# A change to a kernel

A Trainium2 kernel in raw Bass. Each change is traced through the code before it is run; then its result is given, and at the end why.

## The inputs

From the reference program:

~~~python
kernel_name = 'mk_gnn_preln_d4_gnn_r8_c9e156'
~~~

The reference program's inputs, by name, type and shape:

~~~text
x: float32 [6250, 64]
src: int32 [206250]
dst: int32 [206250]
edge_attr_8: float32 [206250, 8]
edge_type_16: int32 [206250]
edge_weight: float32 [206250]
L0_gnn_basis_msg_wt: float32 [64, 64, 16]
L0_gnn_basis_msg_bias: float32 [64, 16]
L0_gnn_basis_self_wt: float32 [64, 64, 16]
L0_gnn_basis_self_bias: float32 [64, 16]
L0_gnn_lin_comb: float32 [1, 16]
L1_gnn_weight: float32 [16, 64, 64]
L3_gnn_W_src: float32 [64, 64]
L3_gnn_b_src: float32 [64]
L3_gnn_W_tgt: float32 [64, 64]
L3_gnn_b_tgt: float32 [64]
L3_gnn_W_edge: float32 [64, 8]
L3_gnn_b_edge: float32 [64]
L3_gnn_W1: float32 [64, 192]
L3_gnn_b1: float32 [64]
L3_gnn_W2: float32 [32, 64]
L3_gnn_b2: float32 [32]
L3_gnn_W3: float32 [1, 32]
L3_gnn_b3: float32 [1]
~~~

## The kernel

This version passes the check below. Parts that the changes do not touch are left out, as marked.

~~~python
from contextlib import ExitStack
import concourse.bass as bass
from concourse import mybir
F32 = mybir.dt.float32
I32 = mybir.dt.int32
I16 = mybir.dt.int16
ALU = mybir.AluOpType
ACT = mybir.ActivationFunctionType
AX = mybir.AxisListType
P = 128
LN_EPS = 1e-5
L2_EPS = 1e-12
NEG_SLOPE = 0.01
G = 8
R = 4
def gnn_kernel(nc, x, src, dst, edge_attr, etype, eweight, msg_wt, msg_b, self_wt, self_b, lin, rel_w,
               W_src, b_src, W_tgt, b_tgt, W_edge, b_edge, W1, b1, W2, b2, W3, b3, out):
    N, D = x.shape
    E = src.shape[0]
    EA = edge_attr.shape[1]
    NREL = rel_w.shape[0]
    NBASE = msg_wt.shape[2]
    H2 = W2.shape[0]
    NODE_BLOCKS = -(-N // P)
    BG = 4
    NJ = -(-NODE_BLOCKS // BG)
    NB = NJ * BG
    NP = NB * P
    TILES = -(-E // P)
    assert NJ % 2 == 1 and NJ >= 5
    NC = -(-(TILES + NODE_BLOCKS - 1) // P)
    STEPS = NC * P
    assert STEPS % (G * R) == 0 and D == 64 and G * EA == 64 and H2 == 32
    NG = STEPS // G
    PAD_DST = NODE_BLOCKS * P - 1
    assert PAD_DST >= N
    DA = D + 1
# ... lines 38 to 43 stand in the diff
    EDGE = 2
    with ExitStack() as ctx:
        def sb(name, shape, dt=F32):
            return ctx.enter_context(nc.sbuf_tensor(name, shape, dt))
        def sem(name):
# ... lines 49 to 56 left out
        tab0 = dram("tab0", (NP, D))
# ... lines 58 to 61 left out
        X = sb("X", [P, NB * D])
        H = sb("H", [P, NB * DA])
        TMP = sb("TMP", [P, NB * D])
        AG = sb("AG", [P, NB * D])
        Xv = X[:].rearrange("p (b f) -> p b f", f=D)
        Hv = H[:].rearrange("p (b f) -> p b f", f=DA)[:, :, 0:D]
        Hone = H[:].rearrange("p (b f) -> p b f", f=DA)[:, :, D:DA]
        TMPv = TMP[:].rearrange("p (b f) -> p b f", f=D)
        AGv = AG[:].rearrange("p (b f) -> p b f", f=D)
        s1 = sb("s1", [P, NB])
        s2 = sb("s2", [P, NB])
        s3 = sb("s3", [P, NB])
        srcT = sb("srcT", [P, STEPS], I32)
        rowT = sb("rowT", [P, STEPS], I32)
        relT = sb("relT", [P, STEPS])
        wT = sb("wT", [P, STEPS])
        blkR = sb("blkR", [1, STEPS], I32)
        idx = sb("idx", [P, R, G], I32)
        gat = sb("gat", [P, R, G * 2 * D])
        S = sb("S", [P, 2, G, P])
        ST = sb("ST", [P, 2, G, P])
# ... lines 83 to 93 left out
        TO = sb("TO", [P, BG * NREL * D])
        HS = sb("HS", [P, 2, BG * DA])
# ... lines 96 to 101 left out
        ident = sb("ident", [P, P])
        stepN = sb("stepN", [P, NC])
        lower = sb("lower", [P, P])
        linB = sb("linB", [DA, NBASE])
        W0 = sb("W0", [DA, 2 * D])
# ... lines 107 to 116 left out
        W3t = sb("W3t", [2 * H2, 2])
        W4 = sb("W4", [DA, 4 * D])
        We = sb("We", [EA, D])
        Web = sb("Web", [G * EA, G, D])
        b1c = sb("b1c", [P, 1])
# ... lines 122 to 134 stand in the diff
        start = sb("start", [P, NC])
        q = sb("q", [P, NC])
        tot = sb("tot", [P, 1])
        tile_i = sb("tile_i", [P, NC], I32)
        tcol = sb("tcol", [P, 2], I32)
        nblk = sb("nblk", [P, 1])
        blkf = sb("blkf", [P, 1])
        blki = sb("blki", [P, 1], I32)
        fld = gat[:, 2, 0:4 * P]
        fld16 = gat[:, 2, 4 * P:5 * P].bitcast(I16).rearrange("p (t e) -> p t e", t=2)
        eo = gat[:, 3, :]
        ps = [ctx.enter_context(nc.psum_tensor(f"ps{i}", [P, 512], F32)) for i in range(8)]
# ... lines 147 to 153 stand in the diff
        gather_ok = [sem(f"gather_ok{r}") for r in range(R)]
        scat_ok = [sem(f"scat_ok{h}") for h in range(2)]
        rows_in = [sem(f"rows_in{r}") for r in range(R)]
        attr_in = [sem(f"attr_in{r}") for r in range(R)]
        tab_out = [sem(f"tab_out{h}") for h in range(2)]
# ... lines 159 to 161 left out
        s_ = sems
# ... lines 163 to 170 left out
        def wait(eng, semaphore, value):
            if not isinstance(value, int) or value > 0:
                eng.wait_ge(semaphore, value)
        def turns(eng, n, body):
            body(0)
            with eng.Fori(1, n - 1) as i:
                body(i)
            body(n - 1)
        def column_turns(eng, body):
            body(0, 0)
            with eng.Fori(0, (NC - 3) // 2) as i:
                for h in range(2):
                    body(i * 2 + (h + 1), 1 - h)
            body(NC - 2, 1)
            body(NC - 1, 0)
        @block.sync
        def _(sp):
# ... lines 188 to 193 left out
            for half, (wt, bias) in enumerate(((msg_wt, msg_b), (self_wt, self_b))):
                wv = srcT if half == 0 else rowT
                sp.dma_start(wv[0:D, 0:D * NBASE].bitcast(F32), wt.rearrange("i o b -> i (o b)")).then_inc(s_["w_in"], 16)
                sp.dma_start(wv[D:DA, 0:D * NBASE].bitcast(F32), bias.rearrange("(u o) b -> u (o b)", u=1)).then_inc(s_["w_in"], 16)
            sp.dma_start(linB[:], lin.to_broadcast([DA, NBASE])).then_inc(s_["w_in"], 16)
            sp.dma_start(WR[:].rearrange("i (r o) -> i r o", r=NREL), rel_w.rearrange("r i o -> i r o")).then_inc(s_["rel_in"], 16)
# ... lines 200 to 210 left out
            sp.dma_start(attrs[0:TF, :], flat[0:TF * P * EA].rearrange("(t j) -> t j", j=P * EA)).then_inc(s_["rec_out"], 16)
            sp.dma_start(attrs[TF:TF + 1, 0:EREST], flat[TF * P * EA:E * EA].rearrange("(u j) -> u j", u=1)).then_inc(s_["rec_out"], 16)
            zeros = pre[:].rearrange("p h f -> p (h f)").bitcast(I32)
            sp.dma_start(attrs[TF:TF + 1, EREST:P * EA], zeros[0:1, 0:P * EA - EREST]).then_inc(s_["rec_out"], 16)
            sp.dma_start(attrs[TF + 1:STEPS, :], zeros[0:STEPS - TF - 1, 0:P * EA]).then_inc(s_["rec_out"], 16)
            sp.wait_ge(s_["src_rows"], 1)
            for f, b in enumerate((srcI, dstI, wI, tyI)):
                sp.dma_start(rec_d.rearrange("(p c) j -> p c j", c=NC)[:, :, f * P:(f + 1) * P],
                             b.rearrange("p (c j) -> p c j", j=P)).then_inc(s_["rec_out"], 16)
            sp.wait_ge(s_["tiles_ok"], 1)
            sp.dma_start(start_d.rearrange("(p c) -> p c", c=NC), start[:]).then_inc(s_["start_out"], 16)
            sp.dma_start(rec_d.rearrange("(p c) j -> p c j", c=NC)[:, :, RW - 1:RW], q[:].bitcast(I32).rearrange("p (c u) -> p c u", u=1),
# ... lines 223 to 228 stand in the diff
                sp.dma_start(src_d[bass.ds(c * P, P), :], fld16[:, 0, :]).then_inc(s_["stair_out"], 16)
                sp.dma_start(blk_d[bass.ds(c * P, P)].rearrange("(p u) -> p u", u=1), blki[:]).then_inc(s_["stair_out"], 16)
                sp.wait_ge(s_["stair_e"], c + 1)
                sp.dma_start(attr_s[bass.ds(c * (P // G), P // G), :, :].rearrange("g p m -> p g m"),
                             eo.rearrange("p (g m) -> p g m", m=G * EA)).then_inc(s_["attr_out"], 16)
            sp.wait_ge(s_["stair_out"], 48 * NC)
            sp.wait_ge(s_["attr_out"], 16 * NC)
            sp.dma_start(blkR[:], blk_d.rearrange("(u s) -> u s", u=1)).then_inc(s_["blk_in"], 16)
            for k in range(G):
# ... lines 238 to 256 stand in the diff
                    sp.wait_ge(s_["mm_ok"], R + 1 + (m * NT + t) * ((NG - 2 * R) // (NH * NT)))
                    sp.dma_start(acc_d[m][t].rearrange("(p u b) f -> p u (b f)", p=P, u=PZ),
                                 pre[:, 0, 0:ACC_ROWS * D // (P * PZ)].rearrange("p (v w) -> p v w", v=1).to_broadcast([P, PZ, ACC_ROWS * D // (P * PZ)])).then_inc(s_["tabs_zero"], 16)
            tables(1, tab1, NREL * D)
            for m in range(NH):
                sp.wait_ge(s_["hop_go"], 2 * m + 1)
                def rows(i):
                    for r in range(R):
                        g = i * R + r
                        wait(sp, s_["hop_M"], m * NG + g - R + 1)
                        for t, tab in enumerate((rel_d, src_d)):
                            sp.dma_start(raw[:, r, t, :], tab[bass.ds(g * G, G), :].rearrange("(u k) e -> u (k e)", u=1)
                                         .to_broadcast([P, G * P])).then_inc(rows_in[r], 16)
# ... lines 270 to 272 left out
                sp.wait_ge(s_["hop_go"], 2 * m + 2)
                for t in range(NT):
                    if t >= 2:
                        sp.wait_ge(s_["sum_mv"], m * NT + t - 1)
# ... lines 277 to 279 left out
            sp.wait_ge(s_["proj_mv"], 3 * NJ * BG)
# ... lines 281 to 296 left out
        def _(pool):
            pool.iota(iotaI[:], [[1, P]], base=0, channel_multiplier=0).then_inc(s_["pool_const"], 1)
            pool.iota(iotaPi[:], [[0, 1]], base=0, channel_multiplier=1).then_inc(s_["pool_const"], 1)
            pool.memset(ident[:], 0.0).then_inc(s_["pool_const"], 1)
            pool.memset(lower[:], 1.0).then_inc(s_["pool_const"], 1)
# ... lines 302 to 306 left out
            pool.iota(tile_i[:], [[P, NC]], base=0, channel_multiplier=1).then_inc(s_["pool_const"], 1)
            pool.wait_ge(s_["rec_out"], 16 * 9)
            def records(c, h):
                pool.wait_ge(s_["tcol_ok"], c + 1)
                if not isinstance(c, int):
                    pool.sem_inc(s_["gathers_begun"], 1)
                pool.indirect_dma_start(rec_buf[h][:, 0:RW].bitcast(I32), None, rec_d,
                                        bass.IndirectOffsetOnAxis(ap=tcol[:, h:h + 1], axis=0)).then_inc(stair_g[h], 16)
            column_turns(pool, records)
            def gathers(n, table, width):
                with pool.Fori(0, NG // R) as i:
                    for r in range(R):
                        pool.wait_ge(s_["idx_ok"], i * R + n * NG + r + 1)
                        pool.sem_inc(s_["gathers_begun"], 1)
                        for k in range(G):
                            pool.indirect_dma_start(gat[:, r, k * width:(k + 1) * width], None, table,
                                                    bass.IndirectOffsetOnAxis(ap=idx[:, r, k:k + 1], axis=0)).then_inc(gather_ok[r], 16)
            for h in range(2):
                pool.wait_ge(tab_out[h], 16 * NJ)
            gathers(0, tab0, D)
            for h in range(2):
                pool.wait_ge(tab_out[h], 32 * NJ)
            gathers(1, tab1.rearrange("n (r f) -> (n r) f", f=D), D)
            pool.wait_ge(s_["tabs_zero"], 16 * NH * NT)
            for m in range(NH):
                def scatters(i):
                    for r in range(R):
                        g = i * R + r
                        pool.wait_ge(s_["rows_ok"], m * NG + g + 1)
                        if not isinstance(g, int):
                            pool.sem_inc(s_["gathers_begun"], 1)
                        for k in range(G):
                            if k % (G // 2) == 0:
                                h = k // (G // 2)
                                wait(pool, scat_ok[h], (m * NG + g) * 16 * (G // 2))
                                if not isinstance(g, int):
                                    pool.sem_inc(s_["gathers_begun"], 1)
                            pool.indirect_dma_start(acc_d[m][k], bass.IndirectOffsetOnAxis(ap=idx[:, r, k:k + 1], axis=0),
                                                    gat[:, r, k * D:(k + 1) * D], None, compute_op=ALU.add).then_inc(scat_ok[k // (G // 2)], 16)
                turns(pool, NG // R, scatters)
            for h in range(2):
                pool.wait_ge(tab_out[h], 48 * NJ)
# ... lines 349 to 358 stand in the diff
            act.copy(W3t[:], ps[1][0:2 * H2, P:P + 2]).then_inc(s_["mlp_Tc"], 2)
            act.wait_ge(s_["mlp_mm"], 1)
            act.wait_ge(s_["zero_ok"], 2)
# ... lines 362 to 376 stand in the diff
                    act.wait_ge(s_["hT_ps"], n * NJ + j + 1)
                    wait(act, s_["proj_ps"], (n * NJ + j - 1) * BG)
                    act.copy(HT[:, q, :], ps[q][0:DA, :]).then_inc(s_["ht_ok"], 1)
                def move(j):
                    for b in range(BG):
# ... lines 382 to 416 stand in the diff
                        g = i * R + r
                        act.wait_ge(s_["sum_ps"], m * NG + g + 1)
                        for h in range(2):
                            wait(act, scat_ok[h], (m * NG + g - R + 1) * 16 * (G // 2))
# ... lines 421 to 429 stand in the diff
            def attr_turn(g, h):
                act.wait_ge(s_["aT_ps"], g + 1)
                act.copy(attrT[:, h, :], ps[5 * h][0:G * EA, 0:P]).then_inc(s_["aT_ok"], 1)
            def edges(i):
                for r in range(R):
                    g = i * R + r
                    if not (isinstance(g, int) and g >= NG - 2):
# ... lines 437 to 444 left out
                    act.wait_ge(s_["mm_ok"], g + (EDGE * NG + R))
                    act.copy(idx[:, q, :], srcT[:, bass.ds((g + (R - 1)) * G, G)]).then_inc(s_["idx_ok"], 1)
# ... lines 447 to 450 left out
        def _(pe):
            pe.wait_ge(s_["const_ok"], 1)
            pe.sem_inc(s_["mm_ok"], R)
            pe.wait_ge(s_["mlp_in"], 16 * 16)
            for k in range(4):
                pe.transpose(ps[0][0:D, k * D:(k + 1) * D], W1n[:, min(k, 2) * D:min(k, 2) * D + D], ident[0:D, 0:D])
            pe.transpose(ps[1][:, 0:2 * H2], W2n[:], ident[0:2 * H2, 0:2 * H2])
            pe.transpose(ps[1][0:2 * H2, P:P + 2], W3n[:], ident[0:2, 0:2])
            pe.transpose(ps[2][0:DA, 0:D], As[:], ident[0:D, 0:D])
            pe.transpose(ps[2][0:DA, 2 * D:3 * D], At[:], ident[0:D, 0:D]).then_inc(s_["mlp_T"], 1)
            pe.wait_ge(s_["mlp_Tc"], 3)
            pe.matmul(ps[2][0:DA, D:2 * D], As[:], W1t[:, 0:D], start=True, stop=True)
            pe.matmul(ps[2][0:DA, 3 * D:4 * D], At[:], W1t[:, D:2 * D], start=True, stop=True)
# ... lines 464 to 481 stand in the diff
                    wait(pe, s_["ht_ok"], n * NJ + j - 1)
                    for b in range(BG):
                        ins = pe.transpose(ps[q][0:DA, b * P:(b + 1) * P], HS[:, q, b * DA:(b + 1) * DA], ident[:])
                    ins.then_inc(s_["hT_ps"], 1)
                def products(j, q):
                    pe.wait_ge(s_["ht_ok"], n * NJ + j + 1)
# ... lines 488 to 495 stand in the diff
                                            start=True, stop=True)
                        ins.then_inc(s_["proj_ps"], 1)
                turn(0, 0)
                for j in (0, 1):
                    turn(j + 1, 1 - j)
                    products(j, j)
                with pe.Fori(1, (NJ - 1) // 2) as i:
                    for h in range(2):
                        turn(i * 2 + (h + 1), 1 - h)
                        products(i * 2 + h, h)
                products(NJ - 1, 0)
            def segment(n):
                def groups(i):
                    for r in range(R):
                        pe.wait_ge(gather_ok[r], i * (16 * G) + (n * (NG // R) + 1) * 16 * G)
                        pe.wait_ge(s_["S_ok"], i * R + n * NG + r + 1)
                        wait(pe, s_["acc_ok"], (i * R + n * NG + r - 1) * G)
                        for k in range(G):
                            ins = pe.matmul(ps[6 + r % 2][:, k * D:(k + 1) * D], S[:, r % 2, k, :], gat[:, r, k * D:(k + 1) * D],
                                            start=True, stop=True)
# ... lines 516 to 525 stand in the diff
            segment(1)
            regs = [pe.alloc_register(f"pe_blk{k}") for k in range(G)]
            def spread(bank, g, h, attributes):
                pe.reg_load(regs, blkR[0:1, bass.ds(g * G, G)])
                cols = [pe.snap(x_, min_val=0, max_val=(NODE_BLOCKS - 1) * D) for x_ in regs]
                if attributes:
                    pe.matmul(ps[bank][:], attrT[:, h, :], Web[:].rearrange("p k f -> p (k f)"), start=True, stop=True)
                for k in range(G):
                    ins = pe.matmul(ps[bank][:, k * D:(k + 1) * D], ST[:, h, k, :], AG[:, bass.ds(cols[k], D)],
                                    start=not attributes, stop=True, skip_group_check=attributes)
                return ins
            for m in range(NH):
                def spread_next(g, h):
                    pe.wait_ge(s_["hop_ST"], m * NG + g + 1)
                    spread(h, g, h, False).then_inc(s_["msg_ps"], 1)
                def hops(i):
                    for r in range(R):
# ... lines 543 to 545 left out
                        pe.wait_ge(s_["msg_ok"], m * NG + g + 1)
                        wait(pe, s_["rows_ok"], m * NG + g - 1)
                        for k in range(G):
                            ins = pe.matmul(ps[2 + h][:, k * D:(k + 1) * D], S[:, h, k, :], pre[:, h, k * D:(k + 1) * D],
                                            start=True, stop=True)
                        ins.then_inc(s_["sum_ps"], 1)
# ... lines 552 to 558 left out
                    pe.sem_inc(s_["turns_begun"], 1)
# ... lines 560 to 564 left out
            def segment_edges(g, r):
# ... lines 566 to 568 left out
                for k in range(G):
                    ins = pe.matmul(ps[6 + h][:, k * D:(k + 1) * D], S[:, h, k, :], gat[:, r, k * 2 * D:k * 2 * D + D],
                                    start=True, stop=True)
                ins.then_inc(s_["mm_ok"], 1)
            def edges(i):
                for r in range(R):
                    g = i * R + r
                    last = isinstance(g, int) and g == NG - 1
# ... lines 577 to 579 left out
                    for k in range(G // 2):
                        ins = pe.transpose(ps[2][:, k * P:(k + 1) * P], pre[:, 0, k * P:(k + 1) * P], ident[:])
# ... lines 582 to 589 left out
                    for k in range(G // 2):
                        ins = pe.matmul(ps[4][:, 2 * k:2 * k + 2], h2r[:, k * P:(k + 1) * P], W3t[:], start=True, stop=True)
# ... lines 592 to 598 left out
        def _(dve):
            steps = [0]
            def chain(ins):
                steps[0] += 1
                ins.then_inc(s_["dve"], 1)
                dve.wait_ge(s_["dve"], steps[0])
            def wide(a):
                return a[:].rearrange("p (b u) -> p b u", u=1).to_broadcast([P, NB, D])
# ... lines 607 to 611 left out
            dve.sem_inc(s_["zero_ok"], 1)
# ... lines 613 to 616 left out
            chain(dve.memset(H[:], 1.0))
            dve.sem_inc(s_["zero_ok"], 1)
            dve.wait_ge(s_["pool_const"], 7)
            dve.tensor_copy(iotaN[:], iotaI[:])
            chain(dve.tensor_copy(iotaP[:], iotaPi[:]))
# ... lines 622 to 642 stand in the diff
                c3 = linB[:].rearrange("i (u b) -> i u b", u=1).to_broadcast([DA, D, NBASE])
                chain(dve.tensor_tensor(v, v, c3, ALU.mult))
                chain(dve.tensor_reduce(W0[:, half * D:(half + 1) * D], v, AX.X, ALU.add))
            dve.sem_inc(s_["w0_ok"], 1)
            dve.wait_ge(s_["edges_in"], 16 * 8)
            hi = TMP[:, 0:STEPS].bitcast(I32)
            dve.tensor_scalar(hi, srcI, 7, None, ALU.logical_shift_right)
            chain(dve.tensor_scalar(srcI, srcI, P - 1, None, ALU.bitwise_and))
            chain(dve.scalar_tensor_tensor(srcI, srcI, float(NB), hi, ALU.mult, ALU.add))
            dve.sem_inc(s_["src_rows"], 1)
            dv = dstI.rearrange("p (c j) -> p c j", j=P)
            dve.tensor_scalar(edgeB[:, 0, :], dv[:, :, 0], 7, None, ALU.logical_shift_right)
            chain(dve.tensor_scalar(edgeB[:, 1, :], dv[:, :, P - 1], 7, None, ALU.logical_shift_right))
            chain(dve.tensor_copy(blo[:], edgeB[:, 0, :]))
            chain(dve.tensor_copy(cnt[:], edgeB[:, 1, :]))
            chain(dve.scalar_tensor_tensor(cnt[:], cnt[:], 1.0, blo[:], ALU.add, ALU.subtract))
# ... lines 659 to 674 stand in the diff
                if not (isinstance(c, int) and c == NC - 1):
                    tiles_of(c + 1, 1 - h)
                rec = rec_buf[h][:].bitcast(I32)
                dve.wait_ge(stair_g[h], (c + 2 - h) * 8)
                wait(dve, s_["stair_out"], c * 48)
                dve.tensor_tensor(blkf[:], rec_buf[h][:, RW - 1:RW], stepN[:, bass.ds(c, 1)], ALU.add)
                dve.tensor_copy(fld[:, 0:P], rec[:, 0:P])
                dve.tensor_copy(fld16[:, 0, :], rec[:, 0:P])
                dve.tensor_copy(fld[:, P:2 * P], rec[:, P:2 * P])
                dve.tensor_copy(fld[:, 3 * P:4 * P], rec[:, 3 * P:4 * P]).then_inc(s_["stair_d"], 1)
                dve.wait_ge(s_["stair_d"], c * 3 + 1)
                dve.tensor_scalar(blki[:], blkf[:], float(D), None, ALU.mult)
                dve.tensor_scalar(nblk[:], blkf[:], -float(P), None, ALU.mult)
                dve.scalar_tensor_tensor(fld[:, 3 * P:4 * P], fld[:, 0:P], float(NREL), fld[:, 3 * P:4 * P],
                                         ALU.mult, ALU.add).then_inc(s_["stair_d"], 1)
                dve.wait_ge(s_["stair_d"], c * 3 + 2)
                dve.tensor_scalar(fld16[:, 1, :], fld[:, P:2 * P], nblk[:, 0:1], None, ALU.add)
                dve.tensor_scalar(fld[:, P:2 * P], fld[:, P:2 * P], nblk[:, 0:1], None, ALU.add).then_inc(s_["stair_f"], 1)
                dve.wait_ge(s_["stair_T"], c + 1)
                dve.tensor_copy(srcT[:, bass.ds(c * P, P)], ps[4][:, 0:P])
                dve.tensor_copy(relT[:, bass.ds(c * P, P)], ps[4][:, P:2 * P])
                dve.tensor_copy(wT[:, bass.ds(c * P, P)], ps[4][:, 2 * P:3 * P])
                dve.tensor_copy(rowT[:, bass.ds(c * P, P)], ps[4][:, 3 * P:4 * P]).then_inc(s_["stair_d"], 1)
                dve.wait_ge(s_["stair_d"], c * 3 + 3)
# ... lines 699 to 723 stand in the diff
                return t[:].rearrange("p (k u) -> p k u", u=1).to_broadcast([P, G, D])
            nview = iotaN[:].rearrange("p (u n) -> p u n", u=1).to_broadcast([P, G, P])
            def one_hot(n, g, h):
                wait(dve, s_["mm_ok"], n * NG + g + (R - 1))
                dve.tensor_tensor(S[:, h, :, :], steps_of(relT, g), nview, ALU.is_equal).then_inc(s_["S_ok"], 1)
            regs = [dve.alloc_register(f"dve_blk{k}") for k in range(G)]
            def accumulate(n, i, r, acc):
                dve.reg_load(regs, blkR[0:1, bass.ds(i * (R * G) + r * G, G)])
                cols = [dve.snap(x_, min_val=0, max_val=(NODE_BLOCKS - 1) * D) for x_ in regs]
                dve.wait_ge(s_["mm_ok"], i * R + (n * NG + r + R + 1))
                for k in range(G):
                    if isinstance(i, int) and n == 0 and (i * R + r) * G + k < 2:
                        pass
                    else:
                        dve.wait_ge(s_["acc_ok"], i * (R * G) + ((n * NG + r) * G + k - 1))
                    a = (acc, TMP)[k % 2][:, bass.ds(cols[k], D)]
                    dve.tensor_tensor(a, a, ps[6 + r % 2][:, k * D:(k + 1) * D], ALU.add).then_inc(s_["acc_ok"], 1)
            def finish(n, acc):
                dve.wait_ge(s_["acc_ok"], (n + 1) * NG * G)
                chain(dve.tensor_tensor(acc[:], acc[:], TMP[:], ALU.add))
            def message_pass(n, acc):
                chain(dve.memset(TMP[:], 0.0))
                one_hot(n, 0, 0)
                def groups(i):
                    for r in range(R):
                        g = i * R + r
                        if not (isinstance(g, int) and g == NG - 1):
                            one_hot(n, g + 1, (r + 1) % 2)
# ... lines 752 to 758 stand in the diff
            chain(dve.tensor_reduce(s2[:], TMPv, AX.X, ALU.add))
            dve.sem_inc(s_["nrm_in"], 1)
            dve.wait_ge(s_["nrm_out"], 1)
            chain(dve.tensor_scalar(s1[:], s3[:], L2_EPS, None, ALU.max))
# ... lines 763 to 772 stand in the diff
            for m in range(NH):
                dve.sem_inc(s_["hop_go"], 1)
                def spreader(g, i, r):
                    dve.wait_ge(rows_in[r], (m * (NG // R) + i + 1) * 32)
                    dve.tensor_scalar(ST[:, r % 2, :, :].rearrange("p k e -> p (k e)"), raw[:, r, 0, :], iotaP[:, 0:1], None,
                                      ALU.is_equal).then_inc(s_["hop_ST"], 1)
                def same_src(g, r):
                    wait(dve, s_["sum_ps"], m * NG + g - 1)
                    dve.tensor_tensor(S[:, r % 2, :, :], raw[:, r, 1, :].rearrange("p (k e) -> p k e", k=G), steps_of(srcT, g),
                                      ALU.is_equal).then_inc(s_["hop_M"], 1)
                def targets(g, h):
                    dve.wait_ge(s_["hop_M"], g + 1)
                    wait(dve, s_["dup_ok"], g * 4)
                    later = TMP[:, 0:G * P].rearrange("p (k e) -> p k e", k=G)
                    dve.tensor_tensor(later, S[:, h, :, :], mask, ALU.mult).then_inc(s_["dup_ok"], 1)
                    dve.tensor_scalar(away[:], srcT[:, bass.ds(g * G, G)], -1.0, junkP[:, 0:1], ALU.mult, ALU.add)
                    dve.wait_ge(s_["dup_ok"], g * 4 + 1)
                    dve.tensor_reduce(dups[:], later, AX.X, ALU.add).then_inc(s_["dup_ok"], 1)
                    dve.wait_ge(s_["dup_ok"], g * 4 + 2)
                    dve.scalar_tensor_tensor(away[:], dups[:], 0.5, away[:], ALU.is_gt, ALU.mult).then_inc(s_["dup_ok"], 1)
                    dve.wait_ge(s_["dup_ok"], g * 4 + 3)
                    dve.tensor_tensor(rowT[:, bass.ds(g * G, G)], away[:], srcT[:, bass.ds(g * G, G)], ALU.add).then_inc(s_["dup_ok"], 1)
                def weighted(g, r):
                    dve.wait_ge(s_["msg_ps"], m * NG + g + 1)
                    dve.tensor_tensor(pre[:, r % 2, :].rearrange("p (k f) -> p k f", f=D),
                                      ps[r % 2][:].rearrange("p (k f) -> p k f", f=D),
                                      steps_of(wT, g, D), ALU.mult).then_inc(s_["msg_ok"], 1)
# ... lines 800 to 815 left out
                dve.wait_ge(s_["sum_ps"], (m + 1) * NG)
                dve.sem_inc(s_["hop_go"], 1)
                for t in range(NT):
                    dve.wait_ge(sum_in[t % 2], (m * (NT // 2) + t // 2 + 1) * 16)
                    part = (TMP[:], TO[:, 0:NB * D])[t % 2]
                    if t == 0:
                        chain(dve.tensor_copy(AG[:], part))
                    else:
                        chain(dve.tensor_tensor(AG[:], AG[:], part, ALU.add))
# ... lines 825 to 833 stand in the diff
                                  ALU.is_equal).then_inc(s_["ST_ok"], 1)
            def rows_of(r, part):
                return gat[:, r, :].rearrange("p (k f) -> p k f", f=2 * D)[:, :, part * D:(part + 1) * D]
            def first_layer(g, i, r):
                dve.wait_ge(s_["pre_ps"], g + 1)
                dve.wait_ge(gather_ok[r], i * (16 * G) + (EDGE * (NG // R) + 1) * 16 * G)
                dve.tensor_tensor(pre[:, 0, :].rearrange("p (k f) -> p k f", f=D), ps[1][:].rearrange("p (k f) -> p k f", f=D),
                                  rows_of(r, 1), ALU.add).then_inc(s_["pre_ok"], 1)
            def edges(i):
                for r in range(R):
# ... lines 844 to 847 left out
                    dve.scalar_tensor_tensor(h1r[:], h1[:], NEG_SLOPE, h1[:], ALU.mult, ALU.max).then_inc(s_["h1_ok"], 1)
# ... lines 849 to 852 left out
                    dve.scalar_tensor_tensor(h2r[:], h2[:], NEG_SLOPE, h2[:], ALU.mult, ALU.max).then_inc(s_["h2_ok"], 1)
# ... lines 854 to 856 left out
                    dve.tensor_scalar(esc[:], ps[4][:, 0:G], b3c[:, 0:1], 0.0, ALU.add, ALU.max).then_inc(s_["esc_ok"], 1)
# ... lines 858 to 886 left out
~~~

## The check

Each version is built for the chip and then run in the instruction-level simulator with its race detector on. The run must end, and the outputs must be finite and agree with the reference within bounds. A version can fail by a data race, a semaphore race, a deadlock, NaN or inf, wrong values, a read of memory that it has not written, or a refusal by the build. The simulator fills memory that was never written with NaN and refuses most reads of bytes that still belong to an earlier tile.

## Change 1, to the kernel above

~~~diff
--- before.py
+++ after.py
@@ -38,6 +38,7 @@
     NH = 3
     assert NC % 2 == 1 and NC >= 5
     assert NB * P + P < 2 ** 15
+    LN_SPLIT = 2 * BG
     RW = (4 + EA) * P + 1
     NT = G
     ACC_ROWS = NP + P
@@ -122,13 +123,12 @@
         b1s = sb("b1s", [P, 1])
         b2c = sb("b2c", [2 * H2, 1])
         b3c = sb("b3c", [P, 1])
-        dstI = TO[:, 0:STEPS].bitcast(I32)
-        srcI = TO[:, STEPS:2 * STEPS].bitcast(I32)
-        wI = AG[:, 0:STEPS].bitcast(I32)
-        tyI = AG[:, STEPS:2 * STEPS].bitcast(I32)
+        dstI = TO[:, BG * D:BG * D + STEPS].bitcast(I32)
+        srcI = TO[:, BG * D + STEPS:BG * D + 2 * STEPS].bitcast(I32)
+        wI = wT[:].bitcast(I32)
+        tyI = relT[:].bitcast(I32)
         rec_buf = (gat[:, 0:2, :].rearrange("p r f -> p (r f)"), S[:].rearrange("p h k n -> p (h k n)"))
         startB = rec_buf[0][:, 0:STEPS]
-        leq = TMP[:, 0:STEPS]
         blo = sb("blo", [P, NC])
         cnt = sb("cnt", [P, NC])
         edgeB = sb("edgeB", [P, 2, NC], I32)
@@ -147,7 +147,7 @@
         SEMS = """src_rows gathers_begun turns_begun zero_ok pool_const const_ok edges_in lin_in w_in w0_ok rel_in mlp_in mlp_const mlp_T mlp_Tc
             mlp_mm mlp_c web_in rec_out attr_out start_out start_in base_mm tcol_ok stair_f
             stair_T stair_e stair_out tiles_ok blk_in stair_done dve stair_d x_in ln_var ln_std ln_ok hs_ok
-            hT_ps ht_ok proj_ps proj_mv proj_act nrm_in nrm_out tabs_zero hop_go hop_ST hop_M msg_ps msg_ok sum_ps rows_ok dup_ok sum_mv idx_ok mm_ok S_ok acc_ok
+            hT_ps ht_ok proj_ps proj_mv nrm_in nrm_out tabs_zero hop_go hop_ST hop_M msg_ps msg_ok sum_ps rows_ok dup_ok sum_mv idx_ok mm_ok S_ok acc_ok
             esc_ok ST_ok aT_ps aT_ok pre_ps pre_ok h1_ps h1_sb h1_ok h2_ps h2_sb h2_ok e_ps ge_ok pass_ok out_in
             """.split()
         sems = {n: sem(n) for n in SEMS}
@@ -223,6 +223,17 @@
                          allow_slow_non_contiguous=True).then_inc(s_["rec_out"], 16)
             sp.wait_ge(s_["start_out"], 16)
             sp.dma_start(startB, start_d.rearrange("(u s) -> u s", u=1).to_broadcast([P, STEPS])).then_inc(s_["start_in"], 16)
+            def tables(n, tab, width):
+                hb = BG // 2
+                def group(j):
+                    for h in range(2):
+                        sp.wait_ge(s_["proj_mv"], (n * NJ + j) * BG + (h + 1) * hb)
+                        if not isinstance(j, int):
+                            sp.sem_inc(s_["turns_begun"], 1)
+                        sp.dma_start(tab.rearrange("(p b) f -> p b f", p=P)[:, bass.ds(j * BG + h * hb, hb), :],
+                                     TO[:, h * hb * width:(h + 1) * hb * width].rearrange("p (b f) -> p b f", f=width)).then_inc(tab_out[h], 16)
+                turns(sp, NJ, group)
+            tables(0, tab0, D)
             with sp.Fori(0, NC) as c:
                 sp.wait_ge(s_["stair_f"], c + 1)
                 sp.dma_start(rel_d[bass.ds(c * P, P), :], fld16[:, 1, :]).then_inc(s_["stair_out"], 16)
@@ -238,19 +249,6 @@
                 if k == 0:
                     sp.wait_ge(s_["mlp_c"], 3)
                 sp.dma_start(Web[k * EA:(k + 1) * EA, k, :], We[:]).then_inc(s_["web_in"], 16)
-            def tables(n, tab, width):
-                hb = BG // 2
-                def group(j):
-                    for h in range(2):
-                        sp.wait_ge(s_["proj_mv"], (n * NJ + j) * BG + (h + 1) * hb)
-                        if not isinstance(j, int):
-                            sp.sem_inc(s_["turns_begun"], 1)
-                        if width > 512:
-                            sp.wait_ge(s_["proj_act"], j * BG + (h + 1) * hb)
-                        sp.dma_start(tab.rearrange("(p b) f -> p b f", p=P)[:, bass.ds(j * BG + h * hb, hb), :],
-                                     TO[:, h * hb * width:(h + 1) * hb * width].rearrange("p (b f) -> p b f", f=width)).then_inc(tab_out[h], 16)
-                turns(sp, NJ, group)
-            tables(0, tab0, D)
             sp.wait_ge(s_["zero_ok"], 2)
             for m in range(NH):
                 for t in range(NT):
@@ -349,10 +347,13 @@
             gathers(EDGE, tab3, 2 * D)
         @block.scalar
         def _(act):
-            def std(n):
-                act.wait_ge(s_["ln_var"], n)
-                act.activation(s3[:], s2[:], ACT.Sqrt).then_inc(s_["ln_std"], 1)
-            std(1)
+            parts = [0]
+            def std(b0, b1):
+                parts[0] += 1
+                act.wait_ge(s_["ln_var"], parts[0])
+                act.activation(s3[:, b0:b1], s2[:, b0:b1], ACT.Sqrt).then_inc(s_["ln_std"], 1)
+            std(0, LN_SPLIT)
+            std(LN_SPLIT, NB)
             act.wait_ge(s_["mlp_T"], 1)
             act.copy(W1t[:], ps[0][0:D, 0:4 * D]).then_inc(s_["mlp_Tc"], 1)
             act.copy(W2t[:], ps[1][:, 0:2 * H2])
@@ -362,15 +363,7 @@
             act.copy(W4[:], ps[2][0:DA, 0:4 * D]).then_inc(s_["mlp_c"], 1)
             act.activation(b1c[:], ps[3][:, 0:1], ACT.Identity, bias=b1s[:, 0:1]).then_inc(s_["mlp_c"], 1)
             act.copy(We[:], ps[3][0:EA, D:2 * D]).then_inc(s_["mlp_c"], 1)
-            def attributes(c):
-                act.wait_ge(s_["stair_T"], c + 1)
-                wait(act, s_["attr_out"], c * 16)
-                for hb in range(2):
-                    o = eo.rearrange("p (s a) -> p a s", a=EA)[:, 4 * hb:4 * hb + 4, :]
-                    ins = act.copy(o, ps[5 + hb][:].rearrange("p (a s) -> p a s", a=4))
-                ins.then_inc(s_["stair_e"], 1)
-            turns(act, NC, attributes)
-            def turn(n):
+            def turn(n, ln_parts):
                 def stage(j, q):
                     wait(act, s_["hT_ps"], n * NJ + j - 1)
                     act.copy(HS[:, q, :], H[:, bass.ds(j * (BG * DA), BG * DA)]).then_inc(s_["hs_ok"], 1)
@@ -382,35 +375,55 @@
                         if b % 2 == 0:
                             wait(act, tab_out[b // 2], (n * NJ + j) * 16)
                         act.wait_ge(s_["proj_ps"], (n * NJ + j) * BG + b + 1)
-                        act.copy(TO[:, b * NREL * D + 512:(b + 1) * NREL * D], ps[3 + 2 * (b % 2)][:]).then_inc(s_["proj_act"], 1)
+                        bank = 2 + 2 * (b % 2)
+                        block_cols = bass.ds(j * (BG * D) + b * D, D)
+                        if n == 0:
+                            act.copy(TO[:, b * D:(b + 1) * D], ps[bank][:, 0:D])
+                            ins = act.copy(AG[:, block_cols], ps[bank][:, D:2 * D])
+                        elif n == 1:
+                            act.copy(TO[:, b * NREL * D:b * NREL * D + 512], ps[bank][:])
+                            ins = act.copy(TO[:, b * NREL * D + 512:(b + 1) * NREL * D], ps[bank + 1][:])
+                        else:
+                            act.copy(TO[:, b * 2 * D:(b + 1) * 2 * D], ps[bank][:, 0:2 * D])
+                            act.copy(TMP[:, block_cols], ps[bank][:, 2 * D:3 * D])
+                            ins = act.copy(AG[:, block_cols], ps[bank][:, 3 * D:4 * D])
+                        ins.then_inc(s_["proj_mv"], 1)
+                act.wait_ge(s_["ln_ok"], ln_parts - 1)
                 stage(0, 0)
-                for j in (0, 1):
-                    stage(j + 1, (j + 1) % 2)
-                    if n == 1:
-                        move(j)
+                stage(1, 1)
+                move(0)
+                if n > 0:
+                    std(LN_SPLIT, NB)
+                act.wait_ge(s_["ln_ok"], ln_parts)
+                stage(2, 0)
+                move(1)
                 with act.Fori(1, (NJ - 1) // 2) as i:
                     for h in range(2):
                         stage(i * 2 + (h + 1), 1 - h)
-                        if n == 1:
-                            move(i * 2 + h)
-                if n == 1:
-                    move(NJ - 1)
+                        move(i * 2 + h)
+                move(NJ - 1)
+            turn(0, 2)
+            def attributes(c):
+                act.wait_ge(s_["stair_T"], c + 1)
+                wait(act, s_["attr_out"], c * 16)
+                for hb in range(2):
+                    o = eo.rearrange("p (s a) -> p a s", a=EA)[:, 4 * hb:4 * hb + 4, :]
+                    ins = act.copy(o, ps[5 + hb][:].rearrange("p (a s) -> p a s", a=4))
+                ins.then_inc(s_["stair_e"], 1)
+            turns(act, NC, attributes)
             def indices(n, table):
                 with act.Fori(0, NG // R) as i:
                     for r in range(R):
                         act.wait_ge(s_["mm_ok"], i * R + n * NG + r + 1)
                         act.copy(idx[:, r, :], table[:, bass.ds(i * (R * G) + r * G, G)]).then_inc(s_["idx_ok"], 1)
-            act.wait_ge(s_["ln_ok"], 1)
-            turn(0)
             act.wait_ge(s_["stair_done"], 1)
             indices(0, srcT)
             act.wait_ge(s_["nrm_in"], 1)
             act.activation(s3[:], s2[:], ACT.Sqrt).then_inc(s_["nrm_out"], 1)
-            std(2)
-            act.wait_ge(s_["ln_ok"], 2)
-            turn(1)
+            std(0, LN_SPLIT)
+            turn(1, 4)
             indices(1, rowT)
-            std(3)
+            std(0, NB)
             for m in range(NH):
                 def out_rows(i):
                     for r in range(R):
@@ -421,9 +434,8 @@
                         act.copy(idx[:, r, :], rowT[:, bass.ds(g * G, G)])
                         act.copy(gat[:, r, 0:G * D], ps[2 + r % 2][:]).then_inc(s_["rows_ok"], 1)
                 turns(act, NG // R, out_rows)
-            std(4)
-            act.wait_ge(s_["ln_ok"], 4)
-            turn(2)
+            std(0, LN_SPLIT)
+            turn(2, 7)
             for r in range(R):
                 act.wait_ge(s_["mm_ok"], EDGE * NG + r + 1)
                 act.copy(idx[:, r, :], srcT[:, r * G:(r + 1) * G]).then_inc(s_["idx_ok"], 1)
@@ -464,18 +476,7 @@
             pe.matmul(ps[3][:, 0:1], W1t[:, 2 * D:4 * D], be[:], start=True, stop=True)
             pe.matmul(ps[3][0:EA, D:2 * D], Ae[:], W1t[:, 2 * D:3 * D], start=True, stop=True).then_inc(s_["mlp_mm"], 1)
             pe.wait_ge(s_["base_mm"], 1)
-            pe.matmul(ps[4][:, 0:1], lower[:], tot[:], start=True, stop=True).then_inc(s_["base_mm"], 1)
-            def columns(c, h):
-                pe.wait_ge(s_["stair_f"], c + 1)
-                for f in range(4):
-                    src_ap = fld[:, f * P:(f + 1) * P] if f != 2 else rec_buf[h][:, 2 * P:3 * P]
-                    pe.transpose(ps[4][:, f * P:(f + 1) * P], src_ap, ident[:])
-                wait(pe, s_["stair_e"], c)
-                for a in range(EA):
-                    ins = pe.transpose(ps[5 + a // 4][:, (a % 4) * P:(a % 4 + 1) * P],
-                                       rec_buf[h][:, 4 * P:(4 + EA) * P].rearrange("p (e a) -> p a e", a=EA)[:, a, :], ident[:])
-                ins.then_inc(s_["stair_T"], 1)
-            column_turns(pe, columns)
+            pe.matmul(ps[7][:, 0:1], lower[:], tot[:], start=True, stop=True).then_inc(s_["base_mm"], 1)
             def project(n, w, width, k):
                 def turn(j, q):
                     pe.wait_ge(s_["hs_ok"], n * NJ + j + 1)
@@ -488,8 +489,6 @@
                     for b in range(BG):
                         bank = 2 + 2 * (b % 2)
                         wait(pe, s_["proj_mv"], (n * NJ + j) * BG + b - 1)
-                        if width > 512:
-                            wait(pe, s_["proj_act"], j * BG + b - 1)
                         for w0 in range(0, width, 512):
                             c = min(512, width - w0)
                             ins = pe.matmul(ps[bank + w0 // 512][:, 0:c], HT[0:k, q, b * P:(b + 1) * P], w[0:k, w0:w0 + c],
@@ -516,10 +515,22 @@
                         ins.then_inc(s_["mm_ok"], 1)
                 turns(pe, NG // R, groups)
             pe.wait_ge(s_["mlp_c"], 3)
+            pe.wait_ge(s_["w0_ok"], 1)
+            project(0, W0, 2 * D, DA)
+            pe.wait_ge(s_["proj_mv"], NJ * BG)
+            def columns(c, h):
+                pe.wait_ge(s_["stair_f"], c + 1)
+                for f in range(4):
+                    src_ap = fld[:, f * P:(f + 1) * P] if f != 2 else rec_buf[h][:, 2 * P:3 * P]
+                    pe.transpose(ps[4][:, f * P:(f + 1) * P], src_ap, ident[:])
+                wait(pe, s_["stair_e"], c)
+                for a in range(EA):
+                    ins = pe.transpose(ps[5 + a // 4][:, (a % 4) * P:(a % 4 + 1) * P],
+                                       rec_buf[h][:, 4 * P:(4 + EA) * P].rearrange("p (e a) -> p a e", a=EA)[:, a, :], ident[:])
+                ins.then_inc(s_["stair_T"], 1)
+            column_turns(pe, columns)
             pe.wait_ge(s_["stair_e"], NC)
             pe.wait_ge(s_["stair_done"], 1)
-            pe.wait_ge(s_["w0_ok"], 1)
-            project(0, W0, 2 * D, DA)
             segment(0)
             pe.wait_ge(s_["rel_in"], 16)
             project(1, WR, NREL * D, D)
@@ -622,21 +633,26 @@
             dve.tensor_scalar(junkP[:], iotaP[:], float(NP), None, ALU.add)
             chain(dve.tensor_copy(stepN[:], tile_i[:]))
             dve.sem_inc(s_["const_ok"], 1)
-            def layernorm(n):
-                chain(dve.tensor_reduce(s1[:], Xv, AX.X, ALU.add))
-                chain(dve.tensor_scalar(s1[:], s1[:], 1.0 / D, None, ALU.mult))
-                chain(dve.tensor_tensor(Hv, Xv, wide(s1), ALU.subtract))
-                chain(dve.tensor_tensor(TMPv, Hv, Hv, ALU.mult))
-                chain(dve.tensor_reduce(s2[:], TMPv, AX.X, ALU.add))
-                chain(dve.tensor_scalar(s2[:], s2[:], 1.0 / D, LN_EPS, ALU.mult, ALU.add))
-                dve.sem_inc(s_["ln_var"], 1)
-                dve.wait_ge(s_["ln_std"], n)
-                chain(dve.reciprocal(s1[:], s3[:]))
-                chain(dve.tensor_tensor(Hv, Hv, wide(s1), ALU.mult))
-                chain(dve.tensor_scalar(Hv, Hv, 0.0, None, ALU.max))
-                dve.sem_inc(s_["ln_ok"], 1)
+            parts = [0]
+            def layernorm(*bounds):
+                for b0, b1 in zip(bounds, bounds[1:]):
+                    parts[0] += 1
+                    xb, hb, tb = Xv[:, b0:b1], Hv[:, b0:b1], TMPv[:, b0:b1]
+                    t1, t2, t3 = s1[:, b0:b1], s2[:, b0:b1], s3[:, b0:b1]
+                    per_row = t1.rearrange("p (b u) -> p b u", u=1).to_broadcast([P, b1 - b0, D])
+                    chain(dve.tensor_reduce(t1, xb, AX.X, ALU.add))
+                    chain(dve.tensor_scalar(t1, t1, 1.0 / D, None, ALU.mult))
+                    chain(dve.tensor_tensor(hb, xb, per_row, ALU.subtract))
+                    chain(dve.tensor_tensor(tb, hb, hb, ALU.mult))
+                    chain(dve.tensor_reduce(t2, tb, AX.X, ALU.add))
+                    chain(dve.tensor_scalar(t2, t2, 1.0 / D, LN_EPS, ALU.mult, ALU.add))
+                    dve.sem_inc(s_["ln_var"], 1)
+                    dve.wait_ge(s_["ln_std"], parts[0])
+                    chain(dve.reciprocal(t1, t3))
+                    chain(dve.scalar_tensor_tensor(hb, hb, 0.0, per_row, ALU.max, ALU.mult))
+                    dve.sem_inc(s_["ln_ok"], 1)
             dve.wait_ge(s_["x_in"], 32)
-            layernorm(1)
+            layernorm(0, LN_SPLIT, NB)
             dve.wait_ge(s_["w_in"], 16 * 5)
             for half, wv in enumerate((srcT, rowT)):
                 v = wv[0:DA, 0:D * NBASE].bitcast(F32).rearrange("i (o b) -> i o b", b=NBASE)
@@ -659,16 +675,24 @@
             chain(dve.tensor_reduce(tot[:], cnt[:], AX.X, ALU.add))
             dve.sem_inc(s_["base_mm"], 1)
             dve.wait_ge(s_["base_mm"], 2)
-            chain(dve.tensor_copy(start[:, 0:1], ps[4][:, 0:1]))
+            chain(dve.tensor_copy(start[:, 0:1], ps[7][:, 0:1]))
             for c in range(1, NC):
                 chain(dve.tensor_tensor(start[:, c:c + 1], start[:, c - 1:c], cnt[:, c - 1:c], ALU.add))
             chain(dve.tensor_tensor(q[:], blo[:], start[:], ALU.subtract))
             dve.sem_inc(s_["tiles_ok"], 1)
             dve.wait_ge(s_["start_in"], 16)
+            first = [max(0, c * P - (NODE_BLOCKS - 1)) for c in range(NC)]
+            wide_c = P + NODE_BLOCKS - 1
+            begun = [TMP[:, c * wide_c:c * wide_c + (c + 1) * P - first[c]] for c in range(NC)]
             for c in range(NC):
-                chain(dve.tensor_scalar(leq, startB, stepN[:, c:c + 1], None, ALU.is_le))
-                chain(dve.tensor_reduce(cnt[:, c:c + 1], leq, AX.X, ALU.add))
-            chain(dve.tensor_scalar(tile_i[:], cnt[:], -1.0, None, ALU.add))
+                last = dve.tensor_scalar(begun[c], startB[:, first[c]:(c + 1) * P], stepN[:, c:c + 1], None, ALU.is_le)
+            chain(last)
+            for c in range(NC):
+                last = dve.tensor_reduce(cnt[:, c:c + 1], begun[c], AX.X, ALU.add)
+            chain(last)
+            for c in range(NC):
+                last = dve.tensor_scalar(tile_i[:, c:c + 1], cnt[:, c:c + 1], float(first[c] - 1), None, ALU.add)
+            chain(last)
             def tiles_of(c, h):
                 dve.tensor_copy(tcol[:, h:h + 1], tile_i[:, bass.ds(c, 1)]).then_inc(s_["tcol_ok"], 1)
             def columns(c, h):
@@ -699,25 +723,6 @@
             tiles_of(0, 0)
             column_turns(dve, columns)
             dve.sem_inc(s_["stair_done"], 1)
-            def projected(n, move):
-                def group(j):
-                    for b in range(BG):
-                        if b % 2 == 0:
-                            wait(dve, tab_out[b // 2], (n * NJ + j) * 16)
-                        dve.wait_ge(s_["proj_ps"], (n * NJ + j) * BG + b + 1)
-                        move(j, b, 2 + 2 * (b % 2)).then_inc(s_["proj_mv"], 1)
-                turns(dve, NJ, group)
-            def move0(j, b, bank):
-                dve.tensor_copy(TO[:, b * D:(b + 1) * D], ps[bank][:, 0:D])
-                return dve.tensor_copy(AG[:, bass.ds(j * (BG * D) + b * D, D)], ps[bank][:, D:2 * D])
-            def move1(j, b, bank):
-                w = NREL * D
-                return dve.tensor_copy(TO[:, b * w:b * w + 512], ps[bank][:])
-            def move3(j, b, bank):
-                dve.tensor_copy(TO[:, b * 2 * D:(b + 1) * 2 * D], ps[bank][:, 0:2 * D])
-                xb = X[:, bass.ds(j * (BG * D) + b * D, D)]
-                dve.tensor_tensor(xb, xb, ps[bank][:, 2 * D:3 * D], ALU.add)
-                return dve.tensor_copy(AG[:, bass.ds(j * (BG * D) + b * D, D)], ps[bank][:, 3 * D:4 * D])
             def steps_of(t, g, width=P):
                 return t[:, bass.ds(g * G, G)].rearrange("p (k u) -> p k u", u=1).to_broadcast([P, G, width])
             def steps_of1(t):
@@ -752,7 +757,6 @@
                         accumulate(n, i, r, acc)
                 turns(dve, NG // R, groups)
                 finish(n, acc)
-            projected(0, move0)
             dve.wait_ge(s_["blk_in"], 16)
             message_pass(0, AG)
             chain(dve.tensor_tensor(TMPv, AGv, AGv, ALU.mult))
@@ -763,10 +767,9 @@
             chain(dve.reciprocal(s1[:], s1[:]))
             chain(dve.tensor_tensor(AGv, AGv, wide(s1), ALU.mult))
             chain(dve.tensor_tensor(Xv, Xv, AGv, ALU.add))
-            layernorm(2)
-            projected(1, move1)
+            layernorm(0, LN_SPLIT, NB)
             message_pass(1, X)
-            layernorm(3)
+            layernorm(0, NB)
             dve.wait_ge(s_["tabs_zero"], 16 * NH * NT)
             chain(dve.tensor_copy(AGv, Hv))
             mask = lower[:].rearrange("p (u n) -> p u n", u=1).to_broadcast([P, G, P])
@@ -825,9 +828,7 @@
                     dve.sem_inc(s_["sum_mv"], 1)
                 chain(dve.tensor_tensor(Hv, Hv, AGv, ALU.add))
             chain(dve.scalar_tensor_tensor(Xv, Hv, 0.25, Xv, ALU.mult, ALU.add))
-            layernorm(4)
-            projected(2, move3)
-            chain(dve.memset(TMP[:], 0.0))
+            layernorm(0, LN_SPLIT, NB)
             def spreader(g, i, r):
                 dve.wait_ge(rows_in[r], NH * (NG // R) * 32 + (i + 1) * 16)
                 dve.tensor_scalar(ST[:, r % 2, :, :].rearrange("p k e -> p (k e)"), raw[:, r, 0, :], iotaP[:, 0:1], None,
~~~

### Trace

1. The diff in order.
   - Adds `LN_SPLIT = 8`.
   - Moves `dstI`/`srcI` up by 256 columns in `TO`; moves `wI`/`tyI` from `AG` to `wT`/`relT`; drops `leq` and `proj_act`.
   - SP: `tables(0)` now precedes the stair loop, without the `proj_act` wait.
   - ACT: `std` and `turn` go by parts; ACT makes all projection moves; `attributes` follows `turn(0)`.
   - PE: the base matmul goes to `ps[7]`; `project(0)` precedes `columns`.
   - DVE: layernorm in parts with a fused relu; windowed `begun` in `TMP`; `projected` and the last `memset(TMP)` are removed.

2. Does everything still fit? `bank + 1` is copied whole, so NREL*D = 1024 and `TO` has 4096 columns. The existing `TO[:, 0:NB * D]` gives NB <= 64, and NJ odd gives NB <= 60. The old `AG[:, STEPS:2*STEPS]` gives 2*STEPS <= NB*D <= 3840. Then 256 + 3840 = 4096, which fits. `wT` and `relT` are exactly STEPS wide.

3. Can the n=0 move damage edge data still being read? It writes `TO[:, 0:256]`, and `dstI` begins at 256. Its `AG` columns no longer hold edge data. `relT`/`wT` are overwritten in `columns` only after a record gather, and Pool waits `rec_out` 16*9 before any gather. The hidden loads and fills of these names cannot be seen; the printed lines close the rest.

4. Is the windowed count right? Partition p, column c holds step c*128+p. Each tile takes at least one step, so start[t] >= t, and tiles from (c+1)*128 up cannot count. With sorted dst, start[t] <= t + NODE_BLOCKS - 1, so a tile below `first[c]` has start < c*128 and always counts. Adding `first[c] - 1` restores both terms: c=0 gives first 0 and adds -1, as before. Slices are at most `wide_c` long. NC <= NB/4 gives at most NB/4*(127+NB) columns, under 64*NB for NB <= 60. No overlap.

5. Only the last of each `begun` loop is chained. VectorE's queue is strict FIFO by the Trainium skill's TensorE page, and the chained wait is on the last instruction's completion. All earlier outputs precede the reduces. The same form carries `cnt` to `tile_i`.

6. Layernorm counts. DVE parts total 2, 2, 1, 2, so 7. ACT calls `std` for 1, 2; 3 and, inside `turn(1, 4)`, 4; `std(0, NB)` is 5; then 6 and, inside `turn(2, 7)`, 7. The ranges agree pairwise. `ln_ok` waits are 1/2, 3/4 and 6/7. Stages 0 and 1 read blocks 0-7 of `H`, which is part one; stage 2 reads block 8 onward after the second part. `max(h,0)*r` equals relu(h*r), since r > 0.

7. Could `turn(1, 4)` deadlock with `move(0)` ahead of `std`? PE runs turn 0, turn 1, products 0, and only then turn 2. Products 0 needs `ht_ok` of stage 0 and `proj_mv` up to base+2. `move(0)` takes each `proj_ps` in turn and raises `proj_mv` to base+4. Stage 2 wants `proj_ps` base+4, already reached. DVE meanwhile waits only for `ln_std` 4, which follows `move(0)`. Middle trip i=1: stage 3 needs products 1, whose highest wait is base+6, and `move(1)` has run. Last: `move(NJ-1)` meets PE's `products(NJ-1, 0)`. No cycle.

8. Table traffic at n=0. Group 0 skips the `tab_out` wait. Group 1 waits `tab_out[0]` >= 16; SP issues that DMA at `proj_mv` 2. SP reaches `tables(0)` after `start_out`, which depends on DVE's `tiles_ok`. DVE needs `base_mm` 2 from PE, issued before `project(0)`. SP also issues `startB` before `tables(0)`, so DVE's stair proceeds until `stair_T`. PE reaches `columns` after `proj_mv` NJ*BG, and ACT reaches `attributes` after `turn(0)`. No cycle.

9. PSUM banks. DVE reads `ps[7]` while projection uses 0, 1, 2, 4. The `columns` transpose into `ps[4]` waits for every move, so ACT has left it. `mlp_Tc` 3 and `mlp_c` 3 free banks 0-3 before projection. For n=1 the increment sits on the copy from `bank + 1`, after the copy from `bank`; ScalarE is strict FIFO, so both reads are done when PE reuses the pair.

10. `TMP` at n=2: ACT writes it as DVE's second part uses it as scratch. `move(0)` touches blocks 0-3 and DVE blocks 8 onward. `move(1)` follows `ln_ok` 7. The value once added to X now seeds the odd accumulator, so a final acc+TMP gives the same sum. The final `finish` lies in the left-out lines; `(acc, TMP)[k % 2]` already requires that addition.

11. Removed DVE moves: does anything depend on DVE order over `AG` or `TMP`? `accumulate` waits `mm_ok`; its matmul waits `gather_ok`; gathers wait `tab_out`; table DMAs wait `proj_mv`. For n=0 and n=1 this covers every move. At n=2 PE reads `AG` in `spread`, perhaps behind `ST_ok` alone (PE lines left out). `ST_ok` needs `rows_in`, and SP runs `sp.wait_ge(s_["proj_mv"], 3*NJ*BG)` after the hops and `tables` work, ahead of the left-out edge rows. The extra 16 in the DVE `rows_in` wait comes from those rows, so all moves are ordered first.

12. Early DVE work beside ACT's projection: at n=1 it clears `TMP` and fills `S`, neither used by ACT then. At n=2 ACT writes `TO` and `AG` after `ln_ok` 6, past DVE's last read of both in the hops.

13. No fault is met in the printed lines. The riskiest access is ACT's unsynchronised-looking seed of `TMP` and `AG` at n=2; the `proj_mv` wait on SP and the gather chain close it. The forecast is a pass, with residual risk in left-out lines.

Verdict before the run: it passes the check (chance of passing: 82 in 100).

### Result

The version failed with a data race.

~~~text
RaceCondition: Single-core race (core 0)
WRITE(gat) without proper synchronization with prior op READ(gat) that updates attr_out to 208, but this WRITE only waited on attr_out >= 192. Both are SDMA packets (numbered per (queue, engine) ring, over the whole run, in the order their producers registered them): prior is packets on HWDGE queue of SP (qSPDynamicHW) engines 0,1,2,3,4,5,6,7,8,9,10,11,12,13,14,15 (#120 on engine 0); current is packets on SWDGE queue 0 (qPoolDynamic) engines 0,1,2,3,4,5,6,7,8,9,10,11,12,13,14,15 (#37 on engine 0): different DMA queues, and nothing but a waited semaphore orders packets across queues. Remedy: wa [cut]
Prior Instruction I-161 :  SP DMACopy out=[dt.float32@attr_s_set:R[SP_tmp_159][[64, 128], [8192, 16], [1, 64]], R64[SP_bcreg1_lo:SP_bcreg1_hi]] in=[dt.float32@gat_set+3072:[[4096, 128], [64, 16], [1, 64]], R64[SP_bcreg1_lo:SP_bcreg1_hi]] queue=qSPDynamicHW mode=Copy oob_is_err=True cce_op=AluOpType.bypass single_packet=False ant_dge_precooked=True  update:S[attr_out]+=16
Current Instruction I-859 :  PL DMACopy out=[dt.float32@gat_set+3072:[[4096, 128], [1, 64]]] in=[dt.float32@tab0_set:[[64, 6656], [1, 64]], dt.int32@idx_set+24:[[32, 128], [1, 1]], R[Pool_last_index_857]] queue=qPoolDynamic mode=Copy oob_is_err=True cce_op=AluOpType.bypass single_packet=False ant_dge_precooked=False  update:S[gather_ok3]+=16
~~~

## Trying a fix

The prior operation is SP's DMA from `eo`, which is `gat[:, 3, :]`, to `attr_s`; as the 13th turn it raises `attr_out` to 208, so NC is 13. The current one is Pool's `tab0` gather into `gat` at 3072, row `r` = 3. Pool inherits only 192 from ACT: `attributes(12)` waits for 12 * 16, then `indices(0, srcT)` raises `idx_ok`. Formerly `tables(0, tab0, D)` followed SP's wait for `16 * NC`, so `tab_out` carried 208; moving that call ahead of the stair loop set off the race. Pool can wait for all of `attr_out` itself. Moving `tables` back would undo the change. The `fld16` reads need nothing: the first two gather passes stop at column 512 of row 2, and `tables(1, ...)` still follows the `stair_out` wait. The message's remedy is cut.

~~~diff
--- before.py
+++ after.py
@@ -322,4 +322,5 @@
             for h in range(2):
                 pool.wait_ge(tab_out[h], 16 * NJ)
+            pool.wait_ge(s_["attr_out"], 16 * NC)
             gathers(0, tab0, D)
             for h in range(2):
~~~

With NC = 13 the new wait asks for 208, the count SP itself waits for, so every read of `eo` has ended before row 3 of `gat` is gathered. It cannot close a cycle: Pool has issued every record gather by then, and SP's stair loop needs nothing from the table gathers. No space is added. What remains is a second fault hidden so far, most likely in the `TMP` seed of the third projection or in left-out edge lines. Chance of passing: 85 in 100.

The patched version passed the check.

The pass confirms that Pool lacked the wait on the last `attr_out` increment; the patched version was not run on a chip. The patch cures the fault and keeps the early `tables(0, tab0, D)`. It also holds back the gathers into rows 0 to 2, which do not touch `eo`, so their overlap with the last attribute DMA is given up. A wait inside the loop before r = 3, or one on ACT before `indices(0, srcT)`, is another place.

## Why change 1 failed

The rule, from the Trainium skill's DMA page, is that only a waited completion semaphore orders these DMAs. Before the change, SP's full `attr_out` wait reached Pool through `tab_out`. The first `indices` trip has no other cover: its `mm_ok` waits are met by `pe.sem_inc(s_["mm_ok"], R)`, while later trips are held by `blk_in`. On a chip, table rows could replace attributes still being read into `attr_s`; actual damage was not tested.

The trace in hindsight. Step 8 left a gap. Its sentence "SP reaches `tables(0)` after `start_out`" holds, but the step then tests only for a cycle and never asks which SP waits Pool had inherited through `tab_out`. Step 11 leans on "gathers wait `tab_out`" for the moves alone. No step listed what the first gathers overwrite.

The printed lines show it: the alias `eo`, the ACT wait at `c * 16` that stops one DMA short, and the R increments given to `mm_ok` in advance. So "No fault is met in the printed lines" in step 13 is false. That step named the `TMP`/`AG` seed as the riskiest access and missed this one; the patched version passed with that seed unchanged.

To carry over. When a DMA block is moved ahead of a wait on its issuing engine, list every consumer of its completion semaphore and check which buffers that wait had protected for them, including aliases. Check the first loop trips too, since a counter incremented in advance does not hold them back.
